# A change to a kernel

A Trainium2 kernel in raw Bass. Each change is traced through the code before it is run; then its result is given, and at the end why.

## The inputs

From the reference program:

~~~python
kernel_name = 'mk_seq_postln_d2_jaxref_r8_af3cf1'
~~~

The reference program's inputs, by name, type and shape:

~~~text
L0_attn_hidden_states: float32 [2, 1024, 128]
L0_attn_in_proj_w: float32 [512, 128]
L0_attn_conv_w: float32 [256, 4]
L0_attn_conv_b: float32 [256]
L0_attn_out_proj_w: float32 [128, 256]
L0_attn_log_dt: float32 [256]
L0_attn_A_re: float32 [256, 16]
L0_attn_A_im: float32 [256, 16]
L0_attn_C_re: float32 [256, 16]
L0_attn_C_im: float32 [256, 16]
L0_attn_D_skip: float32 [256]
L0_ffn_router_w: float32 [128, 64]
L0_ffn_router_b: float32 [64]
L0_ffn_w1: float32 [64, 128, 32]
L0_ffn_b1: float32 [64, 32]
L0_ffn_w2: float32 [64, 32, 128]
L0_ffn_b2: float32 [64, 128]
L0_ffn_sw1: float32 [2, 128, 256]
L0_ffn_sb1: float32 [2, 256]
L0_ffn_sw2: float32 [2, 256, 128]
L0_ffn_sb2: float32 [2, 128]
L1_attn_norm1_w: float32 [128]
L1_attn_norm2_w: float32 [128]
L1_attn_g_wq: float32 [128, 128]
L1_attn_g_kv_down: float32 [128, 32]
L1_attn_g_k_up: float32 [32, 32]
L1_attn_g_v_up: float32 [32, 32]
L1_attn_g_wo: float32 [128, 128]
L1_attn_l_wq: float32 [128, 128]
L1_attn_l_wk: float32 [128, 32]
L1_attn_l_wv: float32 [128, 32]
L1_attn_l_wo: float32 [128, 128]
L1_ffn_Wr: float32 [128, 8]
L1_ffn_br: float32 [8]
L1_ffn_W1: float32 [8, 128, 512]
L1_ffn_W2: float32 [8, 512, 128]
~~~

## The kernel

This version passes the check below. Parts that the changes do not touch are left out, as marked.

~~~python
import numpy as np
from contextlib import ExitStack
import concourse.bass as bass
from concourse import mybir
B, L, DM = 2, 1024, 128
T = B * L
CH = 512
NCH = T // CH
DIN, NST = 256, 16
MH = DIN // 128
Q = 32
NJ = L // Q
GC = 8
NG = MH * 32 // GC
# ... lines 15 to 18 left out
H, KVH, HD, LAT, WIN = 16, 4, 8, 32, 32
QL = 128 - WIN
NL = -(-L // QL)
LP = WIN + NL * QL
# ... lines 23 to 25 left out
EPS_LN, EPS_RMS = 1e-5, 1e-6
MAGIC = 12582912.0
TWO_PI = 6.283185
# ... lines 29 to 32 left out
K_Q31, K_MRE, K_MIM, K_LROW, K_JROW, K_SEL = 0, 1, 2, 3, 36, 68
K_MEAN, K_HEAD, K_DEN, K_ID, K_CAUS, K_BAND, K_N = 72, 200, 328, 456, 584, 712, 808
def constants():
# ... lines 36 to 66 left out
    first = np.tile(np.arange(E2, 0, -1, dtype=np.float32), (128, NT))
    kept = rope[:, :, :32].reshape(2, 2, 32, 2, CH)
    kept = np.concatenate([kept[:, :, :, n % 2] for n in range(NCH)], 2)
    rope = np.concatenate([rope, kept], 3).transpose(0, 2, 1, 3)
    return {"consts": c, "rope": rope, "sel1": sel1.reshape(128, -1),
            "sel2": sel2.reshape(2 * E2, -1), "first": first}
def lay_out(x):
# ... lines 74 to 83 stand in the diff
    for n in names:
        v = x[n].reshape(MH, 4, 32, NST).transpose(1, 3, 0, 2)
        by_state.append(np.broadcast_to(v[:, None], (4, 2, NST, MH, 32)).reshape(128, 64))
# ... lines 87 to 97 stand in the diff
                                 x["L0_ffn_sw1"].transpose(1, 0, 2).reshape(DM, -1)], 1)
    a["m1_b1"] = np.concatenate([x["L0_ffn_b1"].reshape(KB1, 128), x["L0_ffn_sb1"].reshape(KBS, 128)]).T
    w2 = np.concatenate([x["L0_ffn_w2"].reshape(KB1, 128, DM), x["L0_ffn_sw2"].reshape(KBS, 128, DM)])
    a["m1_w2"] = w2.transpose(1, 0, 2).reshape(128, -1)
    a["m1_b2"] = np.concatenate([x["L0_ffn_b2"], x["L0_ffn_sb2"]])
    swap = np.arange(128) ^ 1
# ... lines 104 to 120 left out
def spread(ap, axis, n):
    dims = [list(d) for d in ap.ap]
    return bass.AP(tensor=ap.tensor, offset=ap.offset, ap=dims[:axis] + [[0, n]] + dims[axis:])
def build(nc, dram, out, stages=99):
    f32, f32r, bf16, i32 = (mybir.dt.float32, mybir.dt.float32r, mybir.dt.bfloat16, mybir.dt.int32)
    ALU, ACT, AX = mybir.AluOpType, mybir.ActivationFunctionType, mybir.AxisListType
    ADD, SUB, MUL = ALU.add, ALU.subtract, ALU.mult
    stack = ExitStack()
    def sem(name):
        return stack.enter_context(nc.semaphore(name))
    def sb(name, shape, dt=f32):
        return stack.enter_context(nc.sbuf_tensor(name, shape, dt))
    with stack:
        cst = sb("cst", [128, K_N])
        X = sb("X", [128, T])
        xn = sb("xn", [128, B, LP])
        work = sb("work", [128, 4 * T + 256])
        dev, sq, y0 = (work[:, n * T:(n + 1) * T] for n in range(3))
        wts = {name: sb("w_" + name, list(dram[name].shape)) for name in dram
               if name.split("_")[0] in ("r1", "m1", "norm", "g", "l", "r2", "sel2", "first")
# ... lines 141 to 148 stand in the diff
        def place(at, *shape, dt=f32):
            n = int(np.prod(shape))
            words = n // (2 if dt == bf16 else 1)
            assert at + words <= AREA, (at, shape)
            v = arena[:, at:at + words]
            if dt != f32:
                v = v.bitcast(dt)
            names = "abcd"[:len(shape)]
            return v.rearrange(f"p ({' '.join(names)}) -> p {' '.join(names)}",
                               **{k: s for k, s in zip(names, shape)})
# ... lines 159 to 170 left out
        def halve(eng, high, low, value, done):
            link(eng, eng.tensor_copy(high, value))
            eng.tensor_tensor(low, value, high.bitcast(f32), SUB).then_inc(done, 1)
# ... lines 174 to 178 left out
        def const(at, n, rows=128):
            return cst[0:rows, at:at + n]
        chain = {}
        def link(eng, ins):
            s = chain[eng.engine]
            s[1] += 1
            ins.then_inc(s[0], 1)
            eng.wait_ge(s[0], s[1])
        for e, n in ((nc.vector, "vector_step"), (nc.scalar, "scalar_step"), (nc.gpsimd, "pool_step")):
            chain[e.engine] = [sem(n), 0]
        consts_in, first_in, par_in, wout_in = sem("consts_in"), sem("first_in"), sem("par_in"), sem("wout_in")
        m1_in, attn_in, m2_in = sem("m1_in"), sem("attn_in"), sem("m2_in")
        resid_ready = sem("resid_ready")
# ... lines 192 to 197 left out
        def tok(c):
            return slice(c * CH, (c + 1) * CH)
        def xn_tok(c):
            return xn[:, c // 2, WIN + c % 2 * CH:WIN + (c % 2 + 1) * CH]
        def pe_norm(pe, k, rms):
            if not rms:
                for c in range(NCH):
                    pe.wait_ge(resid_ready, NCH * resid_index[k] + c + 1)
# ... lines 206 to 211 left out
        def act_norm(act, k, rms):
            for c in range(NCH):
                if rms:
                    if k == 2:
                        act.wait_ge(normed, NCH * k - NCH + c + 1)
                    else:
                        act.wait_ge(resid_ready, NCH * resid_index[k] + c + 1)
# ... lines 219 to 223 left out
            for c in range(NCH):
                act.wait_ge(var_ready, NCH * k + c + 1)
                link(act, act.activation(y0[:, tok(c)], bank[4 + c][:, :], ACT.Ln,
                                         bias=eps[:, rms:rms + 1]))
                act.activation(y0[:, tok(c)], y0[:, tok(c)], ACT.Exp, scale=-0.5).then_inc(guess_ready, 1)
# ... lines 229 to 232 left out
        def dve_norm(dve, k, rms):
            if not rms:
                for c in range(NCH):
                    dve.wait_ge(mean_ready, ln_index[k] * NCH + c + 1)
                    dve.tensor_tensor(dev[:, tok(c)], X[:, tok(c)], bank[c][:, :], SUB).then_inc(dev_ready, 1)
            for c in range(NCH):
                dve.wait_ge(guess_ready, NCH * k + c + 1)
                y = y0[:, tok(c)]
                rsqrt_step(dve, y, bank[4 + c][:, :], sq[:, tok(c)], EPS_RMS if rms else EPS_LN)
                if rms:
                    dve.scalar_tensor_tensor(xn_tok(c), X[:, tok(c)], wts["norm_w"][:, k - 2:k - 1], y, MUL, MUL)\
                        .then_inc(normed, 1)
                else:
# ... lines 246 to 319 stand in the diff
                pe.wait_ge(xq_ready, m + 1)
                if k >= 2:
                    pe.wait_ge(uv_used, k - 1)
                for w, b0 in ((EU, 0), (EV, 2)):
                    for c in range(GC):
                        for g in range(4):
                            r = slice(32 * g, 32 * g + 32)
                            ins = pe.matmul(bank[b0 + k % 2][r, 64 * c:64 * c + 64], w[r, 32 * m + c0 + c, :],
                                            xq[r, m, :, c0 + c], start=True, stop=True)
                ins.then_inc(uv_ready, 1)
            def to_outputs(k):
                m, c0 = k // 4, GC * (k % 4)
# ... lines 332 to 338 stand in the diff
                    mc = 32 * m + c0 + c
                    for g in range(4):
                        r = slice(32 * g, 32 * g + 32)
                        o = bank[4 + k % 2][r, 64 * c:64 * c + 64]
                        pe.matmul(o, TP[r, mc, :], xq[r, m, :, c0 + c], start=True, stop=False)
# ... lines 344 to 351 stand in the diff
                if k + 1 < NG:
                    to_states(k + 1)
                to_outputs(k)
            for c in range(NCH):
                pe.wait_ge(gated, NCH * (MH - 1) + c + 1)
                if c == 0:
                    pe.wait_ge(wout_in, 16)
                    pe.wait_ge(y_copied, NG)
                for m in range(MH):
# ... lines 361 to 382 stand in the diff
            k, r, p = tmp
            link(dve, dve.tensor_scalar(x, x, -150.0, 88.0, ALU.max, ALU.min))
            link(dve, dve.tensor_scalar(k, x, LOG2E, MAGIC, MUL, ADD))
            link(dve, dve.tensor_scalar(k, k, MAGIC, None, SUB))
            link(dve, dve.scalar_tensor_tensor(r, k, -LN2H, x, MUL, ADD))
            link(dve, dve.scalar_tensor_tensor(r, k, -LN2L, r, MUL, ADD))
            link(dve, dve.tensor_scalar(p, r, 1 / 5040, None, MUL))
            for co in (1 / 720, 1 / 120, 1 / 24, 1 / 6, 0.5, 1.0):
                link(dve, dve.scalar_tensor_tensor(p, p, co, r, ADD, MUL))
            link(dve, dve.tensor_scalar(scale_i, k, -127.0, 127.0, ALU.max, ADD))
            link(dve, dve.tensor_scalar(scale_i, scale_i, 23, None, ALU.logical_shift_left))
            s = scale_i.bitcast(f32)
            link(dve, dve.tensor_tensor(p, p, s, MUL))
            if em1 is not None:
                link(dve, dve.tensor_scalar(r, s, 1.0, None, SUB))
                link(dve, dve.tensor_tensor(em1, p, r, ADD))
            link(dve, dve.tensor_tensor(ex, p, s, ADD))
        def to_turns(dve, f, w, k):
            link(dve, dve.tensor_scalar(k, w, 1 / (2 * np.pi), MAGIC, MUL, ADD))
            link(dve, dve.tensor_scalar(k, k, MAGIC, None, SUB))
            for part in (C1, C2, C3):
                link(dve, dve.scalar_tensor_tensor(w, k, -part, w, MUL, ADD))
            return dve.tensor_scalar(f, w, 1 / (2 * np.pi), None, MUL)
        def wrap(dve, v, k):
# ... lines 407 to 444 stand in the diff
            link(dve, dve.tensor_tensor(NI, EA, SN2, MUL))
            link(dve, dve.tensor_tensor(t1, are, are, MUL))
            link(dve, dve.tensor_tensor(t2, aim, aim, MUL))
            link(dve, dve.tensor_tensor(t1, t1, t2, ADD))
            link(dve, dve.reciprocal(t3, t1))
            def cmul(re, im, ar, ai, br, bi, conj):
                link(dve, dve.tensor_tensor(t1, ar, br, MUL))
                link(dve, dve.tensor_tensor(t2, ai, bi, MUL))
# ... lines 453 to 456 left out
            cmul(DBR, DBI, NR, NI, are, aim, True)
            link(dve, dve.tensor_tensor(DBR, DBR, t3, MUL))
            link(dve, dve.tensor_tensor(DBI, DBI, t3, MUL))
            cmul(CR, CI, DBR, DBI, cre, cim, False)
            link(dve, dve.tensor_scalar(t1, CI, mim, -2.0, MUL, MUL))
            link(dve, dve.tensor_scalar(t2, CR, mre, 2.0, MUL, MUL))
            link(dve, dve.tensor_tensor(p1, t1, t2, ADD))
            link(dve, dve.tensor_scalar(t1, CI, mre, -2.0, MUL, MUL))
# ... lines 465 to 581 stand in the diff
        best = place(4096, NT, 8)
        rowv = place(4224, 3, NT)
        cwt = place(4352, T)
# ... lines 585 to 591 stand in the diff
        W0 += 128 * (NB1 + KB1)
        sel1 = place_half(W0, KB1, 128)
        W0 += 128 * KB1
        w1_halves = [place_half(W0 + 128 * NB1 * n, NB1, 128) for n in range(2)]
        W0 += 128 * NB1 * 2
        w2_halves = [place_half(W0, NB1, 128), place_half(W0 - 128 * (NB1 * 3 + KB1 * 2), NB1, 128)]
        W0 += 128 * NB1
        x_halves = [[place_half(W0 + CH * (2 * n + a), CH) for a in range(2)] for n in range(2)]
# ... lines 600 to 604 left out
        before = [sum(kb < KB1 for c, kb in steps1[:n]) for n in range(len(steps1) + 1)]
# ... lines 606 to 617 left out
        def sp_moe1(sp):
            names = [n for n in wts]
            for n in names:
                sp.dma_start(wts[n][:, :], dram[n]).then_inc(m1_in, 16)
            sp.wait_ge(y_ready, NG)
            sp.dma_start(m1_w2, dram["m1_w2"].rearrange("p (a b) -> p a b", b=128)).then_inc(late_in, 16)
            sp.dma_start(sel1_f, dram["sel1"].rearrange("p (a b) -> p a b", b=128)).then_inc(late_in, 16)
        def pe_moe1(pe):
# ... lines 626 to 662 left out
            def down(n):
                c, kb = steps1[n]
                if n == first_of[c] and c >= 2:
                    pe.wait_ge(resid_ready, NCH + c - 1)
# ... lines 667 to 709 left out
        def act_moe1(act):
            act.wait_ge(soft_in, 2)
            act.activation(logits, logits, ACT.Exp).then_inc(soft_out, 1)
            for n in range(len(steps1) + 1):
# ... lines 714 to 728 left out
                if n >= 1 and steps1[n - 1][1] < KB1:
# ... lines 730 to 732 left out
                    act.activation(h_halves[m % 3][0], hidw[m % 3], ACT.Copy).then_inc(high_done, 1)
        down_done = sem("down_done")
        def dve_moe1(dve):
# ... lines 736 to 745 left out
            dve.tensor_tensor(logits, logits, spread(rowv[:, 0], 2, E1), SUB).then_inc(soft_in, 1)
# ... lines 747 to 759 left out
            for g in range(NCH):
# ... lines 761 to 764 left out
                dve.tensor_tensor(o[64:128], w[64:128, :], o[64:128].bitcast(f32), SUB).then_inc(cwt_split, 1)
            def result(c):
                dve.wait_ge(m1_out, c + 1)
                dve.tensor_tensor(X[:, tok(c)], X[:, tok(c)], bank[6 + c % 2][:, :], ADD).then_inc(resid_ready, 1)
# ... lines 769 to 802 left out
        in9 = [sem(f"relayout_in{b}") for b in range(B)]
# ... lines 804 to 808 left out
        def pool_attn(pool):
            pool.wait_ge(x_split, NCH)
            pool.wait_ge(normed, 2 * NCH)
            for b in range(B):
# ... lines 813 to 816 left out
                pool.memset(q9[b][0:64, :, L:NL * QL], 0.0).then_inc(pads, 1)
                pool.wait_ge(pads, b + 1)
            for c in range(NCH):
                pool.tensor_copy(x_in[:, tok(c)], X[:, tok(c)]).then_inc(x_kept, 1)
            pool_parts(pool, 0)
            for c in range(NCH):
                pool.wait_ge(x_kept, c + 1)
                pool.wait_ge(normed, NCH * 3 + c + 1)
                pool.tensor_tensor(X[:, tok(c)], X[:, tok(c)], x_in[:, tok(c)], ADD).then_inc(x_added, 1)
            pool_parts(pool, 1)
            pool_core(pool)
        def pool_parts(pool, n):
            for i in range(NIT + 1):
                if i < NIT:
                    j = NIT * n + i
                    pool.wait_ge(high_ready, j + 1)
                    pool.tensor_tensor(rot[i], rot[i], parts[slot_of[j]][:, 0], SUB).then_inc(rest_ready, 1)
# ... lines 834 to 850 left out
        def sp_attn(sp, n):
# ... lines 852 to 855 left out
            sp.dma_start(rope, dram["rope"][n]).then_inc(rope_in, 16)
# ... lines 857 to 883 left out
        def pe_proj(pe, n):
# ... lines 885 to 899 left out
            def project(i):
                j = NIT * n + i
                b0, b1 = item_banks(i)
# ... lines 903 to 929 left out
        def act_proj(act, n):
            if n == 0:
                for c in range(NCH):
                    act.wait_ge(lat_ready, c + 1)
                    act.activation(lat[:, tok(c)], bank[c % 2][0:LAT, :], ACT.Copy).then_inc(lat_copied, 1)
            def squares(i):
# ... lines 936 to 939 left out
                act.activation(rsq[i % 2], rot[i], ACT.Square).then_inc(rsq_ready, 1)
            def part(i, m):
# ... lines 942 to 945 left out
                act.activation(parts[slot_of[j]][:, m], rot[i], ACT.Copy).then_inc((high_ready, mid_ready)[m], 1)
            squares(0)
            squares(1)
            for i in range(NIT + 2):
                if i < NIT:
# ... lines 951 to 955 left out
                    act.activation(rgs[i % 2], rgs[i % 2], ACT.Exp, scale=-0.5).then_inc(gs_ready, 1)
# ... lines 957 to 962 left out
        def dve_proj(dve, n):
# ... lines 964 to 977 left out
            def rotate(i):
                j = NIT * n + i
                b0, b1 = item_banks(i)
                at = L if i == 0 else (i - 1) % 2 * CH
# ... lines 982 to 987 left out
                dve.tensor_tensor(r, r, rot2, ADD).then_inc(rot_ready, 1)
# ... lines 989 to 1026 left out
        def pe_core(pe, n):
# ... lines 1028 to 1069 left out
            def outputs(o):
                at, full, cols, g = wo_group(n, o)
                pe.wait_ge(on_ready, base_o[n] + o + 1)
                if at == 0 and g >= 1:
                    if n == 0:
                        pe.wait_ge(resid_ready, NCH * 2 + g)
                    elif (g - 1) % 3 == 0:
                        pe.wait_ge(added, (g - 1) // 3 + 1)
                    else:
                        pe.wait_ge(resid_ready, NCH * 3 + (g - 1) // 3 * 2 + (g - 1) % 3)
# ... lines 1080 to 1096 left out
        def act_core(act, n):
            U, E, w = units(n), ends(n), width[n]
            for u in range(len(U) + D_GUESS):
                for hp in range(2 if u < len(U) else 0):
# ... lines 1101 to 1105 left out
                    act.activation(p, two[hp][:, :, 0:4 * w], ACT.Exp, scale=HD ** -0.5).then_inc(exp_done, 1)
                if n == 1 and u - D_GUESS in E:
# ... lines 1108 to 1113 left out
                    act.activation(r, r, ACT.Exp, scale=-1.0).then_inc(guessed, 1)
# ... lines 1115 to 1131 left out
        def dve_core(dve, n):
# ... lines 1133 to 1141 left out
            for u in range(len(U) + D_OUT[n]):
# ... lines 1143 to 1166 left out
                if u - D_OUT[n] in E:
                    o = E[u - D_OUT[n]]
                    at, full, (x0, x1), g = wo_group(n, o)
                    if full:
# ... lines 1171 to 1173 left out
                        ins.then_inc(resid_ready if n == 0 or g % 3 > 0 else added, 1)
# ... lines 1175 to 1199 left out
        def sp_moe2(sp):
            sp.wait_ge(pv_done, UG + NL)
            sp.dma_start(m2_w1, dram["m2_w1"]).then_inc(m2_in, 16)
            sp.dma_start(m2_w2, dram["m2_w2"].rearrange("p (a b) -> p a b", b=128)).then_inc(m2_in, 16)
        def pe_moe2(pe):
# ... lines 1205 to 1230 left out
            def up(m):
# ... lines 1232 to 1237 left out
                at = FF2 * e + 128 * k
                product(pe, bank[1 + m % 4][:, :], [w[:, at:at + 128] for w in up_halves], xe[n % 2],
                        True, True).then_inc(up2_ready, 1)
            def down(m):
                n, k = m // KBE, m % KBE
                c, e = n // E2, n % E2
                if e == 0 and k == 0 and c >= 2:
                    pe.wait_ge(resid_ready, NCH * 4 + c - 1)
# ... lines 1246 to 1286 left out
        def dve_moe2(dve):
# ... lines 1288 to 1298 left out
            dve.tensor_tensor(mk2[:, :, E2:], mk2[:, :, 0:E2], spread(mrow[:, 0], 2, E2), MUL).then_inc(mk_ready, 1)
            for c in range(NCH):
                dve.wait_ge(mt_ready, c + 1)
                link(dve, dve.tensor_copy(mt[0:16, tok(c)], bank[1 + c % 2][0:16, :]))
                dve.tensor_copy(mtb[0:16, tok(c)], mt[0:16, tok(c)]).then_inc(mt_copied, 1)
            for c in range(NCH):
                dve.wait_ge(pb_ready, c + 1)
                dve.tensor_copy(pbx[:, tok(c)], bank[1 + c % 2][:, :]).then_inc(pb_copied, 1)
            def result(c):
# ... lines 1308 to 1310 left out
                dve.tensor_tensor(X[:, tok(c)], X[:, tok(c)], t, ADD).then_inc(resid_ready, 1)
# ... lines 1312 to 1322 left out
            for m in range(NCH * E2 * KBE):
# ... lines 1324 to 1327 left out
                dve.tensor_tensor(low, ge[m % 4], high.bitcast(f32), SUB).then_inc(gelu_split, 1)
# ... lines 1329 to 1338 left out
        def _(sp):
# ... lines 1340 to 1349 left out
            if stages >= 4:
                n_norms = 6
            for c in range(NCH):
                sp.wait_ge(normed, NCH * (n_norms - 1) + c + 1)
                sp.dma_start(out[:, tok(c)], X[:, tok(c)]).then_inc(sem_out, 16)
            sp.wait_ge(m2_in, 32) if stages >= 3 else None
# ... lines 1356 to 1361 stand in the diff
                pool_attn(pool)
            if stages >= 4:
                pool_moe2(pool)
        @block.tensor
        def _(pe):
            pe_ssm(pe)
# ... lines 1368 to 1373 left out
                    pe_norm(pe, 2 + n, True)
                    pe_proj(pe, n)
                    pe_core(pe, n)
                pe_norm(pe, 4, False)
            if stages >= 4:
                pe_moe2(pe)
# ... lines 1380 to 1389 stand in the diff
                act_norm(act, 1, 0)
            if stages >= 3:
                for n in range(2):
                    act_norm(act, 2 + n, 1)
                    act_proj(act, n)
                    act_core(act, n)
# ... lines 1396 to 1416 left out
def kernel(**inputs):
# ... lines 1418 to 1421 left out
    dram = {k[3:]: nc.dram_tensor(k, v.shape, mybir.dt.from_np(v.dtype), kind="ExternalInput").ap()
# ... lines 1423 to 1427 left out
~~~

## The check

Each version is built for the chip and then run in the instruction-level simulator with its race detector on. The run must end, and the outputs must be finite and agree with the reference within bounds. A version can fail by a data race, a semaphore race, a deadlock, NaN or inf, wrong values, a read of memory that it has not written, or a refusal by the build. The simulator fills memory that was never written with NaN and refuses most reads of bytes that still belong to an earlier tile.

## Change 1, to the kernel above

~~~diff
--- before.py
+++ after.py
@@ -74,10 +74,10 @@
     a = {}
     a["h_t"] = x["L0_attn_hidden_states"].reshape(T, DM).T
     a["w_in"] = x["L0_attn_in_proj_w"].T
-    cw = x["L0_attn_conv_w"].reshape(MH, 128, 4)
-    cb = x["L0_attn_conv_b"].reshape(MH, 128, 1)
-    ds = x["L0_attn_D_skip"].reshape(MH, 128, 1)
-    a["ssm_col"] = np.concatenate([cw, cb, ds], 2).transpose(1, 0, 2).reshape(128, -1)
+    taps = x["L0_attn_conv_w"].T.reshape(1, -1)
+    a["conv_row"] = np.broadcast_to(taps, (128, 4 * DIN))
+    a["ssm_bias"] = x["L0_attn_conv_b"].reshape(MH, 128).T
+    a["d_skip"] = x["L0_attn_D_skip"].reshape(MH, 4, 32).transpose(1, 0, 2).reshape(4, 64)
     a["w_out"] = x["L0_attn_out_proj_w"].T.reshape(MH, 128, DM).transpose(1, 0, 2).reshape(128, -1)
     names = ("L0_attn_A_re", "L0_attn_A_im", "L0_attn_C_re", "L0_attn_C_im")
     by_state = []
@@ -87,11 +87,6 @@
     ld = x["L0_attn_log_dt"].reshape(MH, 4, 32).transpose(1, 0, 2)
     ld = np.broadcast_to(ld[:, None], (4, 32, MH, 32)).reshape(128, 64)
     a["par_state"] = np.concatenate(by_state + [ld], 1)
-    by_step = []
-    for n in names[:2]:
-        v = x[n].reshape(MH, 4, 32, NST).transpose(1, 0, 2, 3)
-        by_step.append(np.broadcast_to(v[:, None], (4, 32, MH, 32, NST)).reshape(128, -1))
-    a["par_step"] = np.concatenate(by_step, 1)
     a["r1_w"] = x["L0_ffn_router_w"]
     a["r1_b"] = np.broadcast_to(x["L0_ffn_router_b"], (128, E1))
     a["m1_w1"] = np.concatenate([x["L0_ffn_w1"].transpose(1, 0, 2).reshape(DM, -1),
@@ -141,8 +136,8 @@
                and name != "m1_w2"}
         two = [stack.enter_context(nc.psum_tensor(f"banks{i}", [128, 2, CH], f32)) for i in range(4)]
         bank = [two[i // 2][:, i % 2, :] for i in range(8)]
-        eps = sb("eps", [128, 2])
-        ssm_col = sb("ssm_col", [128, MH * 6])
+        eps = sb("eps", [128, 3])
+        ssm_bias = sb("ssm_bias", [128, MH])
         w_out = sb("w_out", [128, MH * 128])
         with nc.sbuf_tensor("arena", [128, AREA], f32) as arena:
             pass
@@ -246,74 +241,83 @@
                     dve.tensor_tensor(X[:, tok(c)], dev[:, tok(c)], y, MUL).then_inc(normed, 1)
         ln_index = {0: 0, 1: 1, 4: 2, 5: 3}
         resid_index = {0: 0, 1: 1, 3: 2, 4: 3, 5: 4}
-        eps_set = sem("eps_set")
         sem_out = sem("sem_out")
-        h_t = X
-        w_in = place(0, 512)
         u = place(0, MH, T)
         at = MH * T
-        w_in = place(at, 512); at += 512
-        sz = place(at, MH, T); at += MH * T
-        xpad = place(at, MH, B, L + 3)
-        y_t = place(at, MH, B * NJ, Q); at += MH * B * (L + 3)
+        w_in = place(at, 2 * DIN); at += 2 * DIN
+        sz = place(at, MH, T)
+        conv_row = place(at, 4, DIN)
+        w_conv = place(at + 4 * DIN, 4, DIN); at += MH * T
+        kpad = place(at, 64, 64)[0:4]
+        y_t = place(at, MH, B * NJ, Q); at += MH * T
         EU = place(at, 64, 32); at += 2048
         EV = place(at, 64, 32); at += 2048
         F1 = place(at, 64, Q + 1); at += 64 * (Q + 1)
-        F2 = place(at, 64, Q + 1); at += 64 * (Q + 1)
         TP = place(at, 64, Q); at += 2048
         cos_j = place(at, 64, NJ); at += 2048
         sin_j = place(at, 64, NJ); at += 2048
-        rho_g = place(at, GC * B * NJ); at += 512
-        pa = place(at, GC * B * NJ); at += 512
-        pb_ = place(at, GC * B * NJ); at += 512
+        rho_g = [place(at + 512 * n, GC * B * NJ) for n in range(2)]; at += 1024
+        pa, pb_, pc, pd = (place(at + 512 * n, GC * B * NJ) for n in range(4)); at += 2048
         hc = [place(at + 512 * n, GC, B, NJ) for n in range(2)]; at += 1024
-        hs = [place(at + 512 * n, GC, B, NJ) for n in range(2)]; at += 1024
         par_state = place(at, 5, 64); at += 320
-        small = place(at, 26, 64); at += 26 * 64
+        d_skip = place(at, 64)[0:4]; at += 64
+        small = place(at, 28, 64); at += 28 * 64
         tmpw = [work[:, n * 2112:(n + 1) * 2112] for n in range(4)]
+        v2, m2, s2, h2 = (w.rearrange("p (c l) -> p c l", l=Q + 1) for w in tmpw)
         xq = work[:, 0:MH * T].rearrange("p (m b c) -> p m b c", m=MH, c=32)
         ysb = work[:, MH * T:2 * MH * T].rearrange("p (m b c) -> p m b c", m=MH, c=32)
-        par_step = sz
-        par_step = place(MH * T + 512 + MH * T, 2, 64, NST)
-        kpad = place(0, 64, 64)[0:4]
         kd = nc.dram_tensor("taps", (4, 64, 64), f32, kind="Internal").ap()
-        xz_ready, xz_out = sem("xz_ready"), sem("xz_out")
-        conv_done, u_ready, xq_ready = sem("conv_done"), sem("u_ready"), sem("xq_ready")
-        tables = sem("tables")
+        h_in, weights_in, d_in, w_conv_ready = (sem(n) for n in ("h_in", "w_in_in", "d_skip_in", "w_conv_ready"))
+        xz_ready, xz_out, xq_ready = sem("xz_ready"), sem("xz_out"), sem("xq_ready")
+        rates_ready = sem("rates_ready")
+        turns_ready = sem("turns_ready")
+        mag_arg, block_turns = sem("mag_arg"), sem("block_turns")
+        kpad_clear, rho_ready = sem("kpad_clear"), sem("rho_ready")
         looked_up = sem("looked_up")
+        blocks_looked_up = sem("blocks_looked_up")
         f_ready, e_ready, taps_ready, taps_copied = sem("f_ready"), sem("e_ready"), sem("taps_ready"), sem("taps_copied")
         taps_out, toeplitz_in = sem("taps_out"), sem("toeplitz_in")
         uv_ready, uv_used, state_ready, y_ready, y_copied = (
             sem(n) for n in ("uv_ready", "uv_used", "state_ready", "y_ready", "y_copied"))
         gated, out_ready = sem("gated"), sem("out_ready")
-        coef_ready = sem("coef_ready")
         def sp_ssm(sp):
+            sp.dma_start(par_state, dram["par_state"].rearrange("p (a b) -> p a b", a=5)).then_inc(par_in, 16)
             sp.dma_start(cst[:, :], dram["consts"]).then_inc(consts_in, 16)
-            sp.dma_start(par_state, dram["par_state"].rearrange("p (a b) -> p a b", a=5)).then_inc(par_in, 16)
-            sp.dma_start(par_step, dram["par_step"].rearrange("p (a b c) -> p a b c", a=2, c=NST)).then_inc(par_in, 16)
-            sp.dma_start(h_t[:, :], dram["h_t"]).then_inc(first_in, 16)
-            sp.dma_start(w_in, dram["w_in"]).then_inc(first_in, 16)
-            sp.dma_start(ssm_col[:, :], dram["ssm_col"]).then_inc(first_in, 16)
+            sp.dma_start(w_in, dram["w_in"]).then_inc(weights_in, 16)
+            sp.dma_start(conv_row, dram["conv_row"].rearrange("p (k c) -> p k c", k=4)).then_inc(weights_in, 16)
+            for b in range(B):
+                sp.dma_start(xn[:, b, WIN:WIN + L], dram["h_t"][:, L * b:L * b + L]).then_inc(h_in, 16)
+            sp.dma_start(ssm_bias[:, :], dram["ssm_bias"]).then_inc(h_in, 16)
+            sp.dma_start(X[:, :], dram["h_t"]).then_inc(first_in, 16)
+            sp.dma_start(d_skip, dram["d_skip"]).then_inc(d_in, 16)
             sp.dma_start(w_out[:, :], dram["w_out"]).then_inc(wout_in, 16)
-            sp.wait_ge(taps_copied, 5)
+            sp.wait_ge(taps_copied, 1)
             sp.dma_start(kd, kpad[:, :, :]).then_inc(taps_out, 16)
             sp.wait_ge(taps_out, 16)
             for q in range(Q):
                 sp.dma_start(TP[q::Q], kd[:, :, Q - 1 - q:2 * Q - 1 - q]).then_inc(toeplitz_in, 16)
         def pe_ssm(pe):
-            pe.wait_ge(first_in, 48)
-            for m in range(2 * MH):
-                for c in range(NCH):
-                    n = NCH * m + c
-                    if n >= 4:
-                        pe.wait_ge(xz_out, n - 3)
-                    pe.matmul(bank[n % 4][:, :], w_in[:, 128 * m:128 * m + 128], h_t[:, tok(c)],
-                              start=True, stop=True).then_inc(xz_ready, 1)
+            pe.wait_ge(h_in, 48)
+            pe.wait_ge(w_conv_ready, 3)
+            for n in range(2 * MH * NCH):
+                m, c = n // NCH, n % NCH
+                if n >= 8:
+                    pe.wait_ge(xz_out, n - 7)
+                if m < MH:
+                    at = WIN + c % 2 * CH
+                    for k in range(4):
+                        ins = pe.matmul(bank[n % 8][:, :], w_conv[:, k, 128 * m:128 * m + 128],
+                                        xn[:, c // 2, at + k - 3:at + k - 3 + CH], start=(k == 0), stop=(k == 3))
+                else:
+                    ins = pe.matmul(bank[n % 8][:, :], w_in[:, 128 * m:128 * m + 128], xn_tok(c), start=True, stop=True)
+                ins.then_inc(xz_ready, 1)
             pe.wait_ge(f_ready, 1)
+            pe.wait_ge(xz_out, 12)
             for n in range(4):
-                pe.matmul(bank[4 + n][0:4, :], const(K_SEL, 4), F1[:, 16 * n:16 * n + 16, 0:Q],
+                pe.matmul(bank[n][0:4, :], const(K_SEL, 4), F1[:, 16 * n:16 * n + 16, 0:Q],
                           start=True, stop=True).then_inc(taps_ready, 1)
             pe.wait_ge(e_ready, 1)
+            pe.wait_ge(taps_copied, 1)
             pe.wait_ge(xz_out, 16)
             def to_states(k):
                 m, c0 = k // 4, GC * (k % 4)
@@ -332,7 +336,6 @@
                 pe.wait_ge(state_ready, k + 1)
                 if k == 0:
                     pe.wait_ge(toeplitz_in, 16 * Q)
-                    pe.wait_ge(taps_copied, 5)
                 if k >= 2:
                     pe.wait_ge(y_copied, k - 1)
                 for c in range(GC):
@@ -344,8 +347,7 @@
                     for g in range(4):
                         r = slice(32 * g, 32 * g + 32)
                         o = bank[4 + k % 2][r, 64 * c:64 * c + 64].rearrange("p (b j) -> p b j", b=B)[:, :, 1:NJ]
-                        pe.matmul(o, F1[r, mc, 1:Q + 1], hc[k % 2][r, c, :, 0:NJ - 1], start=False, stop=False)
-                        ins = pe.matmul(o, F2[r, mc, 1:Q + 1], hs[k % 2][r, c, :, 0:NJ - 1], start=False, stop=True)
+                        ins = pe.matmul(o, F1[r, mc, 1:Q + 1], hc[k % 2][r, c, :, 0:NJ - 1], start=False, stop=True)
                 ins.then_inc(y_ready, 1)
             to_states(0)
             for k in range(NG):
@@ -361,22 +363,62 @@
                     ins = pe.matmul(bank[4 + c][:, :], w_out[:, 128 * m:128 * m + 128], sz[:, m, tok(c)],
                                     start=(m == 0), stop=(m == MH - 1))
                 ins.then_inc(out_ready, 1)
-        def lookup(act, n, dst, src, func, **kw):
-            act.wait_ge(tables, n)
-            act.activation(dst, src, func, **kw).then_inc(looked_up, 1)
+        def pool_ssm(pool):
+            pool.memset(kpad, 0.0).then_inc(kpad_clear, 1)
+            pool.wait_ge(kpad_clear, 1)
+            pool.wait_ge(consts_in, 16)
+            pool.wait_ge(rates_ready, 1)
+            pool.tensor_tensor(m2, spread(A2, 2, Q + 1), spread(const(K_LROW, Q + 1), 1, 64), MUL).then_inc(mag_arg, 1)
+            pool.wait_ge(turns_ready, 1)
+            link(pool, pool.tensor_tensor(sin_j, spread(FR2, 2, NJ), spread(const(K_JROW, NJ), 1, 64), MUL))
+            link(pool, pool.tensor_scalar(cos_j, sin_j, MAGIC, MAGIC, ADD, SUB))
+            pool.tensor_tensor(sin_j, sin_j, cos_j, SUB).then_inc(block_turns, 1)
+            for k in range(NG):
+                if k >= 2:
+                    pool.wait_ge(state_ready, k - 1)
+                at = 32 * (k // 4) + GC * (k % 4)
+                r = rho_g[k % 2]
+                link(pool, pool.tensor_copy(r.rearrange("p (c n) -> p c n", c=GC),
+                                            spread(RHO[:, at:at + GC], 2, B * NJ)))
+                pool.memset(r.rearrange("p (s j) -> p s j", j=NJ)[:, :, 0:1], 0.0).then_inc(rho_ready, 1)
         def act_ssm(act):
-            for n in range(2 * MH * NCH):
+            def silu_x(n):
+                act.wait_ge(xz_ready, n + 1)
                 m, c = n // NCH, n % NCH
+                act.activation(u[:, m, tok(c)], bank[n][:, :], ACT.Silu, bias=ssm_bias[:, m:m + 1]).then_inc(xz_out, 1)
+            for n in range(NCH):
+                silu_x(n)
+            act.wait_ge(mag_arg, 1)
+            act.activation(m2, m2, ACT.Exp).then_inc(looked_up, 1)
+            act.preload_act_table_set("silu_and_others")
+            act.wait_ge(turns_ready, 1)
+            act.activation(SN2, FR2, ACT.Sin, scale=TWO_PI).then_inc(looked_up, 1)
+            act.activation(SH2, FR2, ACT.Sin, scale=TWO_PI / 2).then_inc(looked_up, 1)
+            act.wait_ge(turns_ready, 2)
+            link(act, act.activation(h2, v2, ACT.Sin, scale=TWO_PI / 2))
+            act.activation(s2, v2, ACT.Sin, scale=TWO_PI).then_inc(looked_up, 1)
+            link(act, act.activation(h2, h2, ACT.Square, scale=2 ** 0.5))
+            act.activation(h2, h2, ACT.Identity, scale=-1.0, bias=eps[:, 2:3]).then_inc(looked_up, 1)
+            act.wait_ge(block_turns, 1)
+            link(act, act.activation(cos_j, sin_j, ACT.Sin, scale=TWO_PI / 2))
+            act.activation(sin_j, sin_j, ACT.Sin, scale=TWO_PI).then_inc(blocks_looked_up, 1)
+            link(act, act.activation(cos_j, cos_j, ACT.Square, scale=2 ** 0.5))
+            act.activation(cos_j, cos_j, ACT.Identity, scale=-1.0, bias=eps[:, 2:3]).then_inc(blocks_looked_up, 1)
+            for n in range(NCH, MH * NCH):
+                silu_x(n)
+            for n in range(MH * NCH, 2 * MH * NCH):
                 act.wait_ge(xz_ready, n + 1)
-                if m < MH:
-                    d = xpad[:, m, c // 2, 3 + c % 2 * CH:3 + (c % 2 + 1) * CH]
-                    if n == 0:
-                        act.wait_ge(tables, 4)
-                    act.activation(d, bank[n % 4][:, :], ACT.Copy).then_inc(xz_out, 1)
-                else:
-                    act.activation(sz[:, m - MH, tok(c)], bank[n % 4][:, :], ACT.Silu).then_inc(xz_out, 1)
-        (dt2, _a, A2, W2, FR2, K2, P2, S2, SN2, SH2, EA, EM1, NR, NI, DBR, DBI, CR, CI, RHO, p1, p2, t1, t2, t3, DT1, LD1) = (
-            small[:, i, :] for i in range(26))
+                m, c = n // NCH, n % NCH
+                act.activation(sz[:, m - MH, tok(c)], bank[n % 8][:, :], ACT.Silu).then_inc(xz_out, 1)
+            for k in range(NG):
+                m, c0 = k // 4, GC * (k % 4)
+                act.wait_ge(y_ready, k + 1)
+                act.activation(ysb[:, m, :, c0:c0 + GC],
+                               bank[4 + k % 2][:, :].rearrange("p (c t) -> p t c", c=GC), ACT.Copy).then_inc(y_copied, 1)
+        (dt2, W2, FR2, SN2, SH2, NR, NI, DBR, DBI, CR, CI, p1, p2, t1, t2, t3) = (small[:, i, :] for i in range(16))
+        rates, ex2, em2 = small[:, 16:18], small[:, 18:20], small[:, 20:22]
+        scaled_rates, exp_tmp, exp_scale = small[:, 22:24], [small[:, n:n + 2] for n in (24, 26)], small[:, 14:16]
+        A2, EA, EM1, RHO = rates[:, 0], ex2[:, 0], em2[:, 0], ex2[:, 1]
         are, aim, cre, cim, ldt = (par_state[:, i, :] for i in range(5))
         mre, mim, q31 = const(K_MRE, 1), const(K_MIM, 1), const(K_Q31, 1)
         def exact_exp(dve, x, ex, em1, tmp, scale_i):
@@ -407,38 +449,29 @@
             link(dve, dve.tensor_scalar(k, v, MAGIC, MAGIC, ADD, SUB))
             link(dve, dve.tensor_tensor(v, v, k, SUB))
         def dve_tables(dve):
-            dve.memset(eps[:, 0:1], EPS_LN).then_inc(eps_set, 1)
-            dve.memset(eps[:, 1:2], EPS_RMS).then_inc(eps_set, 1)
-            dve.memset(kpad[:, :, :], 0.0).then_inc(taps_copied, 1)
+            for n, v in enumerate((EPS_LN, EPS_RMS, 1.0)):
+                dve.memset(eps[:, n:n + 1], v)
             for side in (slice(0, WIN), slice(WIN + L, LP)):
-                dve.memset(xn[:, :, side], 0.0)
+                dve.memset(xn[:, :, side], 0.0).then_inc(w_conv_ready, 1)
+            dve.wait_ge(par_in, 16)
+            link(dve, dve.tensor_copy(t1, ldt))
+            exact_exp(dve, t1, dt2, None, (small[:, 24], small[:, 26], small[:, 27]), small[:, 25].bitcast(i32))
+            link(dve, dve.tensor_tensor(W2, dt2, aim, MUL))
+            dve.tensor_tensor(A2, dt2, are, MUL).then_inc(rates_ready, 1)
+            dve.wait_ge(rates_ready, 1)
+            dve.wait_ge(weights_in, 32)
+            dve.tensor_tensor(w_conv, conv_row, spread(w_in[:, 0:DIN], 1, 4), MUL).then_inc(w_conv_ready, 1)
+            to_turns(dve, FR2, W2, t1).then_inc(turns_ready, 1)
+            dve.wait_ge(turns_ready, 1)
             dve.wait_ge(consts_in, 16)
-            dve.wait_ge(par_in, 32)
-            ei = work[:, 0:64].bitcast(i32)
-            tmp = [work[:, 256 + 128 * i:256 + 128 * i + 64] for i in range(3)]
-            link(dve, dve.tensor_copy(t1, ldt))
-            exact_exp(dve, t1, dt2, None, tmp, ei)
-            link(dve, dve.tensor_tensor(A2, dt2, are, MUL))
-            link(dve, dve.tensor_tensor(W2, dt2, aim, MUL))
-            link(dve, dve.tensor_copy(t1, A2))
-            exact_exp(dve, t1, EA, EM1, tmp, ei)
-            link(dve, dve.tensor_scalar(t1, A2, float(Q), None, MUL))
-            exact_exp(dve, t1, RHO, None, tmp, ei)
-            to_turns(dve, FR2, W2, t1).then_inc(tables, 1)
-            dve.wait_ge(tables, 1)
-            a1, f1, v1, k1 = (w[:, 0:1024].rearrange("p (c n) -> p c n", n=NST) for w in tmpw)
-            mag1, s1, h1 = (w[:, 1024:2048].rearrange("p (c n) -> p c n", n=NST) for w in tmpw[:3])
-            dtb = spread(dt2, 2, NST)
-            link(dve, dve.tensor_tensor(a1, par_step[:, 0], dtb, MUL))
-            dve.tensor_tensor(f1, par_step[:, 1], dtb, MUL).then_inc(tables, 1)
-            dve.wait_ge(tables, 2)
-            link(dve, to_turns(dve, f1, f1, k1))
-            link(dve, dve.tensor_scalar(v1, f1, q31, None, MUL))
-            link(dve, dve.tensor_scalar(k1, v1, MAGIC, MAGIC, ADD, SUB))
-            dve.tensor_tensor(v1, v1, k1, SUB).then_inc(tables, 1)
-            dve.memset(xpad[:, :, :, 0:3], 0.0).then_inc(tables, 1)
-            dve.wait_ge(tables, 4)
-            dve.wait_ge(looked_up, 2)
+            lrow = spread(const(K_LROW, Q + 1), 1, 64)
+            link(dve, dve.tensor_tensor(v2, spread(FR2, 2, Q + 1), lrow, MUL))
+            link(dve, dve.tensor_scalar(s2, v2, MAGIC, MAGIC, ADD, SUB))
+            dve.tensor_tensor(v2, v2, s2, SUB).then_inc(turns_ready, 1)
+            link(dve, dve.tensor_copy(scaled_rates[:, 0], A2))
+            link(dve, dve.tensor_scalar(scaled_rates[:, 1], A2, float(Q), None, MUL))
+            exact_exp(dve, scaled_rates, ex2, em2, (exp_tmp[0], exp_tmp[1], small[:, 12:14]), exp_scale.bitcast(i32))
+            dve.wait_ge(looked_up, 3)
             link(dve, dve.scalar_tensor_tensor(t1, SH2, -2.0, SH2, MUL, MUL))
             link(dve, dve.tensor_tensor(t1, t1, EA, MUL))
             link(dve, dve.tensor_tensor(NR, t1, EM1, ADD))
@@ -465,117 +498,82 @@
             link(dve, dve.tensor_scalar(t2, CR, mim, -2.0, MUL, MUL))
             link(dve, dve.tensor_tensor(p2, t1, t2, ADD))
             dve.wait_ge(looked_up, 5)
-            link(dve, dve.scalar_tensor_tensor(h1, h1, -2.0, h1, MUL, MUL))
-            link(dve, dve.scalar_tensor_tensor(EU[:, :, 0:NST], h1, 1.0, mag1, ADD, MUL))
-            link(dve, dve.tensor_tensor(EU[:, :, NST:], s1, mag1, MUL))
-            link(dve, dve.tensor_scalar(EV[:, :, NST:], EU[:, :, 0:NST], -1.0, None, MUL))
-            dve.tensor_copy(EV[:, :, 0:NST], EU[:, :, NST:]).then_inc(e_ready, 1)
+            link(dve, dve.tensor_tensor(h2, h2, m2, MUL))
+            link(dve, dve.tensor_tensor(s2, s2, m2, MUL))
+            dve.tensor_tensor(F1, h2, spread(p1, 2, Q + 1), MUL)
+            link(dve, dve.tensor_tensor(m2, s2, spread(p2, 2, Q + 1), MUL))
+            dve.tensor_tensor(F1, F1, m2, ADD).then_inc(f_ready, 1)
+            dve.wait_ge(f_ready, 1)
+            back = [list(d) for d in h2.ap]
+            xr, yr = (bass.AP(tensor=a.tensor, offset=a.offset + Q - 1, ap=back[:2] + [[-1, Q]]) for a in (h2, s2))
+            eu, ev = (w[:, 0:2048].rearrange("p (c l) -> p c l", l=Q) for w in tmpw[:2])
+            link(dve, dve.tensor_scalar(eu, xr, mre, None, MUL))
+            dve.scalar_tensor_tensor(eu, yr, mim, eu, MUL, ADD)
+            link(dve, dve.tensor_scalar(ev, xr, mim, -1.0, MUL, MUL))
+            link(dve, dve.scalar_tensor_tensor(ev, yr, mre, ev, MUL, ADD))
+            flat = "p c l -> p (c l)"
+            dve.transpose(EU.rearrange(flat), eu.rearrange(flat))
+            dve.transpose(EV.rearrange(flat), ev.rearrange(flat)).then_inc(e_ready, 1)
             dve.wait_ge(e_ready, 1)
-            v2, m2, s2, h2 = (w.rearrange("p (c l) -> p c l", l=Q + 1) for w in tmpw)
-            lrow = spread(const(K_LROW, Q + 1), 1, 64)
-            dve.tensor_tensor(m2, spread(A2, 2, Q + 1), lrow, MUL).then_inc(tables, 1)
-            link(dve, dve.tensor_tensor(v2, spread(FR2, 2, Q + 1), lrow, MUL))
-            link(dve, dve.tensor_scalar(s2, v2, MAGIC, MAGIC, ADD, SUB))
-            dve.tensor_tensor(v2, v2, s2, SUB).then_inc(tables, 1)
-            jrow = spread(const(K_JROW, NJ), 1, 64)
-            link(dve, dve.tensor_tensor(sin_j, spread(FR2, 2, NJ), jrow, MUL))
-            link(dve, dve.tensor_scalar(cos_j, sin_j, MAGIC, MAGIC, ADD, SUB))
-            dve.tensor_tensor(sin_j, sin_j, cos_j, SUB).then_inc(tables, 1)
-            dve.wait_ge(looked_up, 8)
-            link(dve, dve.scalar_tensor_tensor(h2, h2, -2.0, h2, MUL, MUL))
-            link(dve, dve.scalar_tensor_tensor(h2, h2, 1.0, m2, ADD, MUL))
-            link(dve, dve.tensor_tensor(s2, s2, m2, MUL))
-            P1, P2b = spread(p1, 2, Q + 1), spread(p2, 2, Q + 1)
-            link(dve, dve.tensor_tensor(F1, h2, P1, MUL))
-            link(dve, dve.tensor_tensor(m2, s2, P2b, MUL))
-            dve.tensor_tensor(F1, F1, m2, ADD).then_inc(f_ready, 1)
-            link(dve, dve.tensor_tensor(F2, h2, P2b, MUL))
-            dve.wait_ge(f_ready, 1)
-            link(dve, dve.tensor_tensor(m2, s2, P1, MUL))
-            link(dve, dve.tensor_tensor(F2, F2, m2, SUB))
+            dve.wait_ge(xz_out, NCH)
+            dve.transpose(xq[:, 0].rearrange("p b c -> p (b c)"), u[:, 0, :]).then_inc(xq_ready, 1)
+            dve.wait_ge(kpad_clear, 1)
+            dve.wait_ge(d_in, 16)
             for n in range(4):
                 dve.wait_ge(taps_ready, n + 1)
-                dve.tensor_copy(kpad[:, 16 * n:16 * n + 16, Q - 1:2 * Q - 1],
-                                bank[4 + n][0:4, :].rearrange("p (c l) -> p c l", l=Q)).then_inc(taps_copied, 1)
-            dve.wait_ge(looked_up, 10)
-            link(dve, dve.scalar_tensor_tensor(cos_j, cos_j, -2.0, cos_j, MUL, MUL))
-            link(dve, dve.tensor_scalar(cos_j, cos_j, 1.0, None, ADD))
-        def act_tables(act):
-            a1, f1, v1 = (w[:, 0:1024].rearrange("p (c n) -> p c n", n=NST) for w in tmpw[:3])
-            mag1, s1, h1 = (w[:, 1024:2048].rearrange("p (c n) -> p c n", n=NST) for w in tmpw[:3])
-            lookup(act, 1, SN2, FR2, ACT.Sin, scale=TWO_PI)
-            lookup(act, 1, SH2, FR2, ACT.Sin, scale=TWO_PI / 2)
-            lookup(act, 3, s1, v1, ACT.Sin, scale=TWO_PI)
-            lookup(act, 3, h1, v1, ACT.Sin, scale=TWO_PI / 2)
-            lookup(act, 3, mag1, a1, ACT.Exp, scale=q31)
-        def act_tables2(act):
-            v2, m2, s2, h2 = (w.rearrange("p (c l) -> p c l", l=Q + 1) for w in tmpw)
-            lookup(act, 6, m2, m2, ACT.Exp)
-            lookup(act, 6, s2, v2, ACT.Sin, scale=TWO_PI)
-            lookup(act, 6, h2, v2, ACT.Sin, scale=TWO_PI / 2)
-            act.wait_ge(tables, 7)
-            act.activation(cos_j, sin_j, ACT.Sin, scale=TWO_PI / 2).then_inc(looked_up, 1)
-            act.wait_ge(looked_up, 9)
-            act.activation(sin_j, sin_j, ACT.Sin, scale=TWO_PI).then_inc(looked_up, 1)
+                ins = dve.tensor_copy(kpad[:, 16 * n:16 * n + 16, Q - 1:2 * Q - 1],
+                                      bank[n][0:4, :].rearrange("p (c l) -> p c l", l=Q))
+            link(dve, ins)
+            dve.tensor_tensor(kpad[:, :, Q - 1], kpad[:, :, Q - 1], d_skip, ADD).then_inc(taps_copied, 1)
+            dve.wait_ge(xz_out, MH * NCH)
+            dve.transpose(xq[:, 1].rearrange("p b c -> p (b c)"), u[:, 1, :]).then_inc(xq_ready, 1)
+            dve.wait_ge(blocks_looked_up, 2)
         def dve_ssm(dve):
-            dve.wait_ge(taps_out, 16)
-            for m in range(MH):
-                for b in range(B):
-                    n = B * m + b
-                    dve.wait_ge(xz_out, NCH * m + 2 * b + 2)
-                    o = u[:, m, L * b:L * b + L]
-                    col = ssm_col[:, 6 * m:6 * m + 6]
-                    link(dve, dve.tensor_scalar(o, xpad[:, m, b, 0:L], col[:, 0:1], None, MUL))
-                    for k in range(1, 4):
-                        ins = dve.scalar_tensor_tensor(o, xpad[:, m, b, k:k + L], col[:, k:k + 1], o, MUL, ADD)
-                        if k < 3:
-                            link(dve, ins)
-                    ins.then_inc(conv_done, 1)
-            for m in range(MH):
-                dve.wait_ge(u_ready, B * (m + 1))
-                dve.transpose(xq[:, m].rearrange("p b c -> p (b c)"), u[:, m, :]).then_inc(xq_ready, 1)
+            def turn_back(m):
+                dve.wait_ge(y_copied, 4 * (m + 1))
+                dve.wait_ge(taps_out, 16)
+                link(dve, dve.transpose(y_t[:, m].rearrange("p b c -> p (b c)"),
+                                        ysb[:, m].rearrange("p b c -> p (b c)")))
+            def gate(m):
+                yt = y_t[:, m].rearrange("p b c -> p (b c)")
+                dve.wait_ge(xz_out, NCH * (MH + m + 1))
+                for c in range(NCH):
+                    dve.tensor_tensor(sz[:, m, tok(c)], yt[:, tok(c)], sz[:, m, tok(c)], MUL).then_inc(gated, 1)
             for k in range(NG):
                 m, c0 = k // 4, GC * (k % 4)
                 cj = spread(cos_j[:, 32 * m + c0:32 * m + c0 + GC, :], 2, B)
                 sj = spread(sin_j[:, 32 * m + c0:32 * m + c0 + GC, :], 2, B)
                 g4 = "p (c b j) -> p c b j"
-                pa4, pb4 = pa.rearrange(g4, c=GC, b=B), pb_.rearrange(g4, c=GC, b=B)
-                rho4 = rho_g.rearrange("p (c b j) -> p c (b j)", c=GC, b=B)
-                link(dve, dve.tensor_copy(rho4, spread(RHO[:, 32 * m + c0:32 * m + c0 + GC], 2, B * NJ)))
+                pa4, pb4, pc4, pd4 = (v.rearrange(g4, c=GC, b=B) for v in (pa, pb_, pc, pd))
+                uk, vk = (bank[b0 + k % 2][:, :].rearrange(g4, c=GC, b=B) for b0 in (0, 2))
+                if k >= 1:
+                    dve.wait_ge(state_ready, k)
                 dve.wait_ge(uv_ready, k + 1)
-                link(dve, dve.tensor_tensor(pa4, bank[k % 2][:, :].rearrange(g4, c=GC, b=B), cj, MUL))
-                link(dve, dve.memset(rho_g.rearrange("p (s j) -> p s j", j=NJ)[:, :, 0:1], 0.0))
-                dve.tensor_tensor(pb4, bank[2 + k % 2][:, :].rearrange(g4, c=GC, b=B), sj, MUL).then_inc(uv_used, 1)
+                dve.tensor_tensor(pa4, uk, cj, MUL)
+                dve.tensor_tensor(pb4, vk, sj, MUL)
+                dve.tensor_tensor(pc4, vk, cj, MUL)
+                dve.tensor_tensor(pd4, uk, sj, MUL).then_inc(uv_used, 1)
                 dve.wait_ge(uv_used, k + 1)
-                link(dve, dve.tensor_tensor(pa, pa, pb_, ADD))
-                link(dve, dve.tensor_tensor_scan(pb_, rho_g, pa, 0.0, MUL, ADD))
+                dve.tensor_tensor(pa, pa, pb_, ADD)
+                link(dve, dve.tensor_tensor(pc, pc, pd, SUB))
+                dve.wait_ge(rho_ready, k + 1)
+                dve.tensor_tensor_scan(pb_, rho_g[k % 2], pa, 0.0, MUL, ADD)
+                link(dve, dve.tensor_tensor_scan(pd, rho_g[k % 2], pc, 0.0, MUL, ADD))
+                dve.tensor_tensor(pa4, pb4, cj, MUL)
+                link(dve, dve.tensor_tensor(pc4, pd4, sj, MUL))
                 if k >= 2:
                     dve.wait_ge(y_ready, k - 1)
-                link(dve, dve.tensor_tensor(hc[k % 2], pb4, cj, MUL))
-                dve.tensor_tensor(hs[k % 2], pb4, sj, MUL).then_inc(state_ready, 1)
-            for m in range(MH):
-                dve.wait_ge(y_copied, 4 * (m + 1))
-                link(dve, dve.transpose(y_t[:, m].rearrange("p b c -> p (b c)"),
-                                        ysb[:, m].rearrange("p b c -> p (b c)")))
-                yt = y_t[:, m].rearrange("p b c -> p (b c)")
-                for c in range(NCH):
-                    link(dve, dve.scalar_tensor_tensor(yt[:, tok(c)], u[:, m, tok(c)], ssm_col[:, 6 * m + 5:6 * m + 6],
-                                                       yt[:, tok(c)], MUL, ADD))
-                    dve.tensor_tensor(sz[:, m, tok(c)], yt[:, tok(c)], sz[:, m, tok(c)], MUL).then_inc(gated, 1)
+                dve.tensor_tensor(hc[k % 2], pa4, pc4, SUB).then_inc(state_ready, 1)
+                if k == 5:
+                    turn_back(0)
+                if k == 6:
+                    gate(0)
+            turn_back(1)
+            gate(1)
+            dve.wait_ge(first_in, 16)
             for c in range(NCH):
                 dve.wait_ge(out_ready, c + 1)
-                dve.tensor_tensor(X[:, tok(c)], h_t[:, tok(c)], bank[4 + c][:, :], ADD).then_inc(resid_ready, 1)
-        def act_ssm2(act):
-            for n in range(MH * B):
-                m, b = n // B, n % B
-                act.wait_ge(conv_done, n + 1)
-                o = u[:, m, L * b:L * b + L]
-                act.activation(o, o, ACT.Silu, bias=ssm_col[:, 6 * m + 4:6 * m + 5]).then_inc(u_ready, 1)
-            for k in range(NG):
-                m, c0 = k // 4, GC * (k % 4)
-                act.wait_ge(y_ready, k + 1)
-                act.activation(ysb[:, m, :, c0:c0 + GC],
-                               bank[4 + k % 2][:, :].rearrange("p (c t) -> p t c", c=GC), ACT.Copy).then_inc(y_copied, 1)
+                dve.tensor_tensor(X[:, tok(c)], X[:, tok(c)], bank[4 + c][:, :], ADD).then_inc(resid_ready, 1)
         logits = place(0, NT, E1)
         kept = place(1024, NT, E1)
         cw2 = place(2048, NT, 2, E1)
@@ -585,7 +583,7 @@
         cw_halves = place_half(6400, T)
         hid = [place(8448 + CH * n, CH) for n in range(3)]
         hidw = [place(9984 + CH * n, CH) for n in range(3)]
-        W0 = -(-(MH * T * 2 + 512 + MH * B * (L + 3)) // 8) * 8
+        W0 = MH * T * 3 + 512
         NB1 = KB1 + KBS
         m1_w2 = place(W0, NB1, 128)
         sel1_f = place(W0 + 128 * NB1, KB1, 128)
@@ -1356,6 +1354,7 @@
             sp.wait_ge(sem_out, 16 * NCH)
         @block.gpsimd
         def _(pool):
+            pool_ssm(pool)
             if stages >= 2:
                 pool_moe1(pool)
             if stages >= 3:
@@ -1380,10 +1379,7 @@
                 pe_norm(pe, 5, False)
         @block.scalar
         def _(act):
-            act_tables(act)
             act_ssm(act)
-            act_tables2(act)
-            act_ssm2(act)
             act_norm(act, 0, 0)
             if stages >= 2:
                 act_moe1(act)
~~~

### Trace

**1. Hunks in the diff's order.**
- Inputs: `conv_row`, `ssm_bias` and `d_skip` replace `ssm_col`; `par_step` goes.
- `eps` gains a third column (1.0). `ssm_bias` becomes an SBUF tensor.
- Layout: `w_conv` and `conv_row` sit inside `sz`, `kpad` over `y_t`; `rho_g` is doubled, `pc` and `pd` are new, `hs`, `F2` and `xpad` go, `small` has 28 slots.
- Semaphores: `tables` is replaced by `rates_ready`, `turns_ready`, `mag_arg`, `block_turns`, `rho_ready` and others.
- PE: the convolution becomes four matmuls per bank over 8 banks; taps use banks 0-3; one state matmul remains in the outputs.
- `pool_ssm` is new on gpsimd. `act_ssm` merges all ACT work. `dve_tables` and `dve_ssm` are rewritten.
- `W0 = MH * T * 3 + 512`. The block bodies call `pool_ssm` and only `act_ssm`.

**2. Space.** Does the arena grow? New layout in words: 4096 + 512 + 4096 + 4096 = 12800; EU and EV reach 16896; F1 (2112) 19008; TP 21056; cos/sin 25152; rho_g 26176; pa to pd 28224; hc 29248; par_state 29568; d_skip 29632; small 31424. The old layout ended near 32844, so this one shrinks. `W0` is 12800, where `EU` starts, and its first DMA follows `sp.wait_ge(y_ready, NG)`, after the last PE reads of EU, EV, F1, TP and hc.

**3. Convolution.** Are pads, weights and tokens there? `pe.wait_ge(h_in, 48)` covers two `h_t` halves and the bias. `pe.wait_ge(w_conv_ready, 3)` counts two pad memsets and the `w_conv` product, all from DVE. For c=0, k=0 the read starts at column 29, inside the zeroed 0..31; c=1 starts at 541, real tokens. `w_conv` is built after `dve.wait_ge(weights_in, 32)`. ACT writes `sz` over it from n=8, after `xz_ready` 9, when all eight convolution groups are finished. The operands are ordered.

**4. Banks and progress.** At n=8 PE waits `xz_out` 1; n=12 needs 5, so `silu_x(4)`, behind ACT's tables. Those need DVE and Pool, which by then wait on nothing from PE. n=15 needs 8. Taps in banks 0-3 wait `xz_out` 12, which frees n=8..11. `to_states(0)` waits `taps_copied` 1 and `xz_out` 16. No cycle appears: DVE's `taps_ready` waits need `xz_out` 12, which ACT gives without DVE's later work.

**5. Overlays in `work`.** tmpw covers 4 × 2112 = 8448 = 4T + 256 columns. `xq[:, 0]` (0:2048) overwrites `eu` after `dve.wait_ge(e_ready, 1)`; `xq[:, 1]` likewise overwrites `ev`. `ysb` (4096:8192) is written by ACT only after `y_ready`, itself behind `e_ready`. `kpad` is overwritten by `y_t` after `dve.wait_ge(taps_out, 16)`.

**6. Algebra.** With masks, `eu` is cos on real partitions and sin on imaginary; `ev` is sin and −cos. The reversed patterns start at l = 31, step −1, and the 32×32 transposes place q on partitions. `pa` is Re/Im of U·e^(−ij); `pc` is its partner, (Im, −Re). `hc = pb·cj − pd·sj` gives the rotated state on both halves, and `F1` holds 2Re and −2Im, so one matmul replaces F1 with F2. D skip is added to column Q−1, tap 0. The values look right.

**7. ACT tables.** `looked_up` rises 1 (m2), 2 (SN2), 3 (SH2), 4 (s2), 5 (h2); DVE waits 3, then 5. `eps[:, 2:3]` is read after `turns_ready` 2, a later DVE increment than its memset. The table load named by `preload_act_table_set` is in unseen builder code; the Trainium skill does not say whether silu's set holds Sin.

**8. Slots of `small`.** `exact_exp(scaled_rates, ex2, em2, ...)` uses slots 22:24, 24:26, 26:28, 12:14 (p2, t1) and 14:16 (t2, t3). p2 and t1 to t3 are not live there. `RHO = ex2[:, 1]`, slot 19, and is written first by the end of this call, as `exact_exp` finishes with `ex = p + s`.

**9. Who orders Pool's read of `RHO`?** Pool's waits in order are `kpad_clear` 1, `consts_in` 16, `rates_ready` 1, `turns_ready` 1, and its own link counts. Then at k=0: `at = 0`, no `state_ready` wait because `if k >= 2` is false, and `pool.tensor_copy(..., spread(RHO[:, at:at + GC], 2, B * NJ))` reads slot 19, columns 0..7. k=1 reads columns 8..15, again with no wait.

On DVE the order is: A2 with `rates_ready` 1; `w_conv`; FR2 with `turns_ready` 1; three v2 operations of 2112 elements with `turns_ready` 2; then `scaled_rates` and the long `exact_exp` that writes `ex2`. Both increments that Pool waits on come before the write. Could `turns_ready` 1 cover it? It rises at FR2, a whole call earlier. Could `pool_step` or `block_turns` cover it? Both are Pool's own increments. `rho_ready` runs the other way, Pool to DVE.

From k=2 on, `state_ready` ≥ 1 puts the read after DVE's scan, which is behind the write. Only k=0 and k=1 are uncovered. The engines are independent processors that synchronise only through semaphores, as the Trainium skill's big-picture page says, so the write of `ex2` and these reads are unordered.

**10. How close in time?** After `turns_ready` 1 Pool runs three 2048-element operations; the skill measures a two-input add of that size on GPSIMD at about 4.5 µs, giving roughly 11 µs. DVE runs three 2112-element operations at about 2.3 µs and around twenty short ones, a similar total. Neither order is assured; an early read would take never-written bytes.

**11. Remaining places.** `rho_g[k % 2]` at k=2 waits `state_ready` 1, past the scans of k=0. `hc` reuse waits `y_ready` k−1. `pa` to `pd` are reused after `state_ready` k. `X` is updated after `first_in` 16. `cos_j` and `sin_j` pass Pool to ACT through `block_turns` 1, and to DVE through `blocks_looked_up` 2. These close.

**12. Weighing.** One fault stands: Pool's k=0 and k=1 reads of `RHO` are not ordered with DVE's write of `ex2`. The missing order holds on every schedule, so a race detector should report it; a refused early read of never-written bytes depends on timing and ranks below. The forecast is a data race in SBUF.

Verdict before the run: it fails with a data race (chance of passing: 6 in 100).

### Result

The version failed with a data race.

~~~text
RaceCondition: Single-core race (core 0)
READ(arena) without proper synchronization with prior op WRITE(arena) which is DVE instruction #54, but this READ is only synchronized with DVE instructions through #31.
Prior Instruction I-8069 : DVE TensorTensor wait:S[vector_step]>=44 out=[dt.float32@arena_set+30784:[[33000, 128], [1, 128]]] in=[dt.float32@arena_set+30400:[[33000, 128], [1, 128]], dt.float32@arena_set+30528:[[33000, 128], [1, 128]]] op=AluOpType.add  update:S[vector_step]++1
Current Instruction I-266 :  PL TensorCopy out=[dt.float32@arena_set+25152:[[33000, 128], [1, 512]]] in=[dt.float32@arena_set+30848:[[33000, 128], [1, 8], [0, 64]]]  update:S[pool_step]++1
~~~

## Trying a fix

Step 9 found this fault. DVE #54 writes slots 18:20 of `small` (30784), which is `ex2`; Pool's copy reads slot 19 (30848), which is `RHO`. A Pool wait on `f_ready` 1, raised behind the linked write, supplies the missing order before k=0.

~~~diff
--- before.py
+++ after.py
@@ -374,4 +374,5 @@
             link(pool, pool.tensor_scalar(cos_j, sin_j, MAGIC, MAGIC, ADD, SUB))
             pool.tensor_tensor(sin_j, sin_j, cos_j, SUB).then_inc(block_turns, 1)
+            pool.wait_ge(f_ready, 1)
             for k in range(NG):
                 if k >= 2:
~~~

`f_ready` rises once, on DVE after the linked `ex2` write, so every read of `RHO` is covered, k=0 and k=1 included. No cycle appears: `f_ready` needs `looked_up` 5, which needs `mag_arg` and `turns_ready` but no `rho_ready`, and `block_turns` is raised before the new wait. The remaining risk is a second fault that the early race report hid, in an overlay, a count or the table load; a pass is still the likelier result. Chance of passing: 77 in 100.

The patched version passed the check.

The pass confirms that the missing order was the fault and that no cycle follows in the simulator; the patched version was not run on a chip. The patch cures the fault with slightly more order than needed: the copies for k=0 and k=1 give up any overlap with DVE's work between the write of `ex2` and the `F1` add. A semaphore raised right after `exact_exp(dve, scaled_rates, ...)` would order them more tightly.

## Why change 1 failed

The rule, from the Trainium skill's big-picture page, is that engines run in parallel and only semaphores order them. Before the change DVE made the copy itself, `link(dve, dve.tensor_copy(rho4, ...))`, after its own linked writes of `RHO`, so no other engine had to be ordered.

A chip would be exposed too: an early copy takes bad decay factors. That outcome was not run.

The trace in hindsight. Step 9 decided it, and the message bears it out.

Step 10 is false in one figure: "three 2112-element operations at about 2.3 µs". The middle one is a `tensor_scalar`, which the Trainium skill lists at 1227 ns for 2048 fp32 elements in SBUF, so about 1.2 to 1.3 µs. The verdict did not rest on these times.

The doubt of step 7 about the table set stays open: the patched version passing shows only that it causes no fault in this check. Steps 3, 4 and 11 named no second fault, and that pass agrees for the simulator.

To carry over. When a copy moves from the engine that produced its source to another engine, find the instruction that writes the source and check that the new reader waits, directly or through another engine's waits, on that instruction's own increment or that of a later compute instruction or drain of its engine (a trailing nop's, with no wait on the write and no drain before it, is not a completion signal), on the first loop trips as well as later ones.
